# A change to a kernel

A Trainium2 kernel in Tile for eight cores. Each change is traced through the code before it is run; then its result is given, and at the end why.

## The inputs

From the reference program:

~~~python
kernel_name = 'mk_flamingo_gated_d2_seqx_r8_106057'
~~~

The reference program's inputs, by name, type and shape, before any split over the cores:

~~~text
x: bfloat16 [4, 256, 128]
ctx_768: bfloat16 [4, 512, 96]
g_xattn: bfloat16 [2]
g_ffn: bfloat16 [2]
L0_xattn_Wq: bfloat16 [128, 128]
L0_xattn_bq: bfloat16 [128]
L0_xattn_Wk: bfloat16 [96, 128]
L0_xattn_bk: bfloat16 [128]
L0_xattn_Wv: bfloat16 [96, 128]
L0_xattn_bv: bfloat16 [128]
L0_ffn_w_gate: bfloat16 [352, 128]
L0_ffn_w_up: bfloat16 [352, 128]
L0_ffn_w_down: bfloat16 [128, 352]
L1_xattn_Wq: bfloat16 [128, 128]
L1_xattn_bq: bfloat16 [128]
L1_xattn_Wk: bfloat16 [96, 128]
L1_xattn_bk: bfloat16 [128]
L1_xattn_Wv: bfloat16 [96, 128]
L1_xattn_bv: bfloat16 [128]
L1_xattn_W1: bfloat16 [128, 256]
L1_xattn_b1: bfloat16 [256]
L1_xattn_W2: bfloat16 [256, 128]
L1_xattn_b2: bfloat16 [128]
L1_ffn_Wr: bfloat16 [128, 8]
L1_ffn_W1: bfloat16 [8, 128, 512]
L1_ffn_b1: bfloat16 [8, 512]
L1_ffn_W2: bfloat16 [8, 512, 128]
L1_ffn_b2: bfloat16 [8, 128]
~~~

## The kernel

This version passes the check below. Lines that stand in the diff are not repeated here, as marked.

~~~python
import numpy as np
import concourse.tile as tile
from concourse import bass, mybir
F32 = mybir.dt.float32
BF16 = mybir.dt.bfloat16
I32 = mybir.dt.int32
U32 = mybir.dt.uint32
ALU = mybir.AluOpType
AF = mybir.ActivationFunctionType
AX = mybir.AxisListType
ET = mybir.EngineType
EPS = 1e-5
TIE = 1.0 - 2.0 ** -21
RND = 2.0 ** -22
FLOOR = 6e-12
LIMIT = 60.0
SC0 = 1.0 / np.sqrt(128.0)
SC1 = 1.0 / np.sqrt(8.0)
CORES = ("core_a", "core_b", "hbm")
def input_shard_spec():
    return {
        "x": (("core_a", "core_b"), "hbm", None),
        "ctx_768": (("core_a", "core_b"), None, None),
        "L0_ffn_w_gate": (CORES, None),
        "L0_ffn_w_up": (CORES, None),
        "L0_ffn_w_down": (CORES, None),
# ... lines 27 to 43 stand in the diff
    s.dma_start(out=wq0[:], in_=ins["L0_xattn_Wq"][:, :])
    ctx = T("ctx", [128, 4, 96], BF16)
    sy.dma_start(out=ctx[:], in_=ins["ctx_768"][0].rearrange("(p c) k -> p c k", c=4))
    wk0 = T("wk0", [96, 128], BF16)
    s.dma_start(out=wk0[:], in_=ins["L0_xattn_Wk"][:, :])
    bq0 = T("bq0", [128, 1], BF16)
    sy.dma_start(out=bq0[:], in_=ins["L0_xattn_bq"][:].unsqueeze(1))
    ws = T("ws", [120, 176], BF16)
    v.memset(ws[0:88, 128:176], 0.0)
    sy.dma_start(out=ws[0:44, 0:128], in_=ins["L0_ffn_w_gate"][:, :])
    sy.dma_start(out=ws[44:88, 0:128], in_=ins["L0_ffn_w_up"][:, :])
    sy.dma_start(out=ws[88:120, :], in_=ins["L0_ffn_w_down"].rearrange("r (h i) -> (r h) i", h=2))
    wv0 = T("wv0", [97, 128], BF16)
    sy.dma_start(out=wv0[0:96, :], in_=ins["L0_xattn_Wv"][:, :])
    sy.dma_start(out=wv0[96:97, :], in_=ins["L0_xattn_bv"][:].unsqueeze(0))
    gts = T("gts", [128, 4], BF16)
    sy.dma_start(out=gts[:, 0:2], in_=ins["g_xattn"][:].unsqueeze(0).broadcast_to([128, 2]))
    wk1 = T("wk1", [96, 128], BF16)
    sy.dma_start(out=wk1[:], in_=ins["L1_xattn_Wk"][:, :])
    wv1 = T("wv1", [97, 128], BF16)
    sy.dma_start(out=wv1[0:96, :], in_=ins["L1_xattn_Wv"][:, :])
    sy.dma_start(out=wv1[96:97, :], in_=ins["L1_xattn_bv"][:].unsqueeze(0))
    sy.dma_start(out=gts[:, 2:4], in_=ins["g_ffn"][:].unsqueeze(0).broadcast_to([128, 2]))
    wq1 = T("wq1", [128, 128], BF16)
    sy.dma_start(out=wq1[:], in_=ins["L1_xattn_Wq"][:, :])
    cols = T("cols", [128, 3], BF16)
    sy.dma_start(out=cols[:, 0:1], in_=ins["L1_xattn_bq"][:].unsqueeze(1))
    sy.dma_start(out=cols[:, 1:3], in_=ins["L1_xattn_b1"].rearrange("(j p) -> p j", p=128))
    b2b = T("b2b", [128, 128], BF16)
# ... lines 73 to 92 stand in the diff
    v.memset(onesb[:], 1.0)
    junk = T("junk", [128, 8])
    s.activation(junk[:], onesf[:, 0:8], AF.Exp)
    mhalf = T("mhalf", [128, 1])
    v.memset(mhalf[:], -0.5)
    stats = {}
    for nm in "abcd":
        st = stats[nm] = T("st" + nm, [128, 9])
        v.memset(st[:, 6:8], 0.0)
        v.memset(st[:, 8:9], 128 * EPS)
    pay = T("pay", [128, 120])
    wall = T("wall", [128, 8, 120])
    def wall_exchange():
        with tc.collective(replica_groups=group, shared_outs=[wall[:]], sems=1) as cc:
            (recv,) = cc.sems
            yield
            cc.remote_dma_broadcast_einops(wall[:], pay[:], remote_sem=recv, repeat="R p f -> S p R f")
            cc.wait_inc(recv, 16, acquire=[wall[:]])
        yield
    wx = wall_exchange()
    next(wx)
    identb = T("identb", [128, 128], BF16)
    g.affine_select(out=identb[:], in_=onesb[:], pattern=[[-1, 128]], compare_op=ALU.is_equal, fill=0.0, base=0, channel_multiplier=1)
    ident = T("ident", [128, 128])
    g.affine_select(out=ident[:], in_=onesf[:], pattern=[[-1, 128]], compare_op=ALU.is_equal, fill=0.0, base=0, channel_multiplier=1)
    ctxT = T("ctxT", [97, 512], BF16)
    v.memset(ctxT[96:97, :], 1.0)
    v0 = T("v0", [128, 4, 130])
    v.memset(v0[:, :, 128:130], 1.0)
    v.memset(pay[64:128, 88:120], 0.0)
    over = T("over", [128, 2], BF16)
    v.memset(over[:], 0.0)
    v1 = T("v1", [128, 4, 16, 9], BF16)
    v.memset(v1[:, :, :, 8:9], 1.0)
# ... lines 127 to 144 stand in the diff
        mv = T("mv" + nm + tag, [128, 2])
        v.bn_aggr(out=mv[:], in_=st[:])
        rstd = T("rstd" + nm + tag, [128, 1])
        g.tensor_tensor(out=rstd[:], in0=mv[:, 1:2], in1=mhalf[:], op=ALU.pow)
        return mv[:, 0:1], rstd[:]
    def transposed(xin, nm, dt=F32, eng=v):
        p = bank("pt" + nm, dt)
        pe.transpose(p[:, 0:128], xin, ident[:] if dt == F32 else identb[:])
# ... lines 153 to 159 stand in the diff
        bc = lambda t: t.unsqueeze(2).broadcast_to([P, nb, 16])
        am = T("am" + nm, [P, nb])
# ... lines 162 to 168 stand in the diff
        if rstd is None:
# ... lines 170 to 180 stand in the diff
        ex = T("fe" + nm, [P, n])
        v.tensor_scalar(out=ex[:].bitcast(I32), in0=xn[:].bitcast(I32), scalar1=0x7F800000, scalar2=0x400000, op0=ALU.bitwise_and, op1=ALU.bitwise_or)
        if rstd is not None:
            s6 = T("s6" + nm, [P, nb])
            v.tensor_scalar(out=s6[:], in0=am[:], scalar1=rstd, scalar2=FLOOR, op0=ALU.mult, op1=ALU.max)
            g.tensor_scalar(out=sneg[:], in0=s6[:], scalar1=-f / (6 * RND), scalar2=0.0, op0=ALU.mult, op1=ALU.add)
        yield "fe"
# ... lines 188 to 198 stand in the diff
            if not isinstance(x, str) or x == stop:
                return x
    mean, rstd = ln_stats(xb[:], "a")
    pw = bank("pw", BF16)
    pe.transpose(pw[:, 0:128], wq0[:], identb[:])
    pct = bank("pct", BF16)
    for c in range(4):
        pe.transpose(pct[0:96, c * 128:(c + 1) * 128], ctx[:, c, :], identb[:])
# ... lines 207 to 224 stand in the diff
    v.tensor_scalar(out=qhi[:], in0=pq[0:96, 0:128], scalar1=bqk[:], scalar2=None, op0=ALU.add)
    qlo = T("qlo", [96, 128], BF16)
    v.scalar_tensor_tensor(out=qlo[:], in0=pq[0:96, 0:128], scalar=bqk[:], in1=qhi[:], op0=ALU.add, op1=ALU.subtract)
    ws3 = ws[:].rearrange("p (b k) -> p b k", k=16)
    qw = quant("w", 120, ws3, ws3, floor=True)
    tg = T("tg", [128, 4])
    p0 = T("p0", [128, 512])
    x1 = T("x1", [128, 128])
    x2 = T("x2", [128, 128])
    mx = T("mx", [128, 1])
    def scores0(safe):
        pst = bank("pst")
        if safe:
            dg = T("dg", [128, 128], BF16)
            v.tensor_scalar(out=dg[:], in0=identb[:], scalar1=mx[:], scalar2=-1.0, op0=ALU.mult, op1=ALU.mult)
        for i, q in enumerate((qhi, qlo)):
            for c in range(4):
# ... lines 242 to 295 stand in the diff
        v.tensor_scalar(out=xc[:], in0=x1[:], scalar1=mean, scalar2=None, op0=ALU.subtract)
        xc3 = xc[:].rearrange("p (b k) -> p b k", k=16)
        if not tag:
# ... lines 299 to 349 stand in the diff
                w = wallb[0:88, :, 176 + j * 32:208 + j * 32].rearrange("p r (q h) -> p r q h", h=2)[:, :, :, h]
                pe.matmul(pf[:, 0:128].rearrange("p (r q) -> p r q", r=8), hTs[h][:, j * 128:(j + 1) * 128], w, start=(h == 0 and j == 0), stop=(h == 1 and j == 1))
        v.scalar_tensor_tensor(out=x2[:], in0=pf[:, 0:128], scalar=tg[:, 2:3], in1=x1[:], op0=ALU.mult, op1=ALU.add)
    ffn0()
    p1 = T("p1", [128, 16, 512], BF16)
    on = T("on", [128, 128], BF16)
    q1 = T("q1", [128, 128], BF16)
    def queries1(tag=""):
        mean, rstd = ln_stats(x2[:], "c", tag)
        xn = T("xnc" + tag, [128, 128], BF16)
        v.tensor_scalar(out=xn[:], in0=x2[:], scalar1=mean, scalar2=rstd, op0=ALU.subtract, op1=ALU.mult)
        xnT = transposed(xn[:], "c" + tag, BF16)
        pq1 = bank("pq1")
        pe.matmul(pq1[:, 0:128], wq1[:], xnT[:], start=True, stop=True)
        v.tensor_scalar(out=q1[:], in0=pq1[:, 0:128], scalar1=cols1[:, 0:1], scalar2=None, op0=ALU.add)
    def at(hh):
        return hh if isinstance(hh, int) else bass.ds(hh, 1)
    def scores1(hh, gp, safe=None):
        pt = pair("pt1")
        for c in range(4):
            for i in range(2):
                gi = 2 * gp + i
                r = slice(gi * 32, gi * 32 + 32)
                o = pt[:, i, c * 128:(c + 1) * 128]
                pe.matmul(o, km[r, hh, c * 128:(c + 1) * 128], q1[r, :], start=True, stop=safe is None)
# ... lines 375 to 384 stand in the diff
        for i in range(2):
            a = 2 * gp + i
            o = po1[0][:, (a * 3 + hh) * 9:(a * 3 + hh) * 9 + 9] if hh < 3 else po1[1][:, a * 9:a * 9 + 9]
            for c in range(4):
                pe.matmul(o, p1[:, hh * 4 + a, c * 128:(c + 1) * 128], v1v[:, c, a, hh, :], start=(c == 0), stop=(c == 3))
    def normalized1(k, r, po):
        n = 3 if k == 0 else 1
        po4 = po.rearrange("p (a r d) -> p a r d", r=n, d=9)
        rc1 = T("rc1%d" % k, [128, 4, n])
        v.reciprocal(rc1[:], po4[:, :, :, 8])
# ... lines 395 to 402 stand in the diff
        if k + 1 < 8:
# ... lines 404 to 428 stand in the diff
            v.tensor_reduce(out=qn[:], in_=pqn[0:16, 0:128], axis=AX.X, op=ALU.max)
# ... lines 430 to 453 stand in the diff
            v1h = T("v1h", [128, 4, 4, 9], BF16)
            v.tensor_copy(v1h[:], v1v[:, :, :, bass.ds(hh, 1), :].rearrange("p c a o d -> p c a (o d)"))
            mxp = T("mxp", [128, 128], BF16)
            v.memset(mxp[:], 0.0)
            for gi in range(4):
                psx = bank("psx")
                r = slice(gi * 32, gi * 32 + 32)
                pe.matmul(psx[:], q1[r, :], kmh[r, :], start=True, stop=True)
                mt = T("mt%d" % gi, [128, 1])
                v.tensor_reduce(out=mt[:], in_=psx[:], axis=AX.X, op=ALU.max)
                v.tensor_scalar(out=mxp[:, gi * 32:gi * 32 + 1], in0=mt[:], scalar1=-1.0, scalar2=None, op0=ALU.mult)
            pm = bank("pm", BF16)
# ... lines 466 to 476 stand in the diff
                        r = slice(gi * 32, gi * 32 + 32)
# ... lines 478 to 497 stand in the diff
        pe.matmul(ph1[j][:, 0:128], w11[:, j * 128:(j + 1) * 128], onT[:], start=True, stop=True)
    v.tensor_scalar(out=h1[:, 0:128], in0=ph1[0][:, 0:128], scalar1=cols1[:, 1:2], scalar2=0.0, op0=ALU.add, op1=ALU.max)
# ... lines 500 to 581 stand in the diff
~~~

## The check

Each version is built for the chip and then run in the instruction-level simulator with its race detector on. The run must end, and the outputs must be finite and agree with the reference within bounds. A version can fail by a data race, a semaphore race, a deadlock, NaN or inf, wrong values, a read of memory that it has not written, or a refusal by the build. The simulator fills memory that was never written with NaN and refuses most reads of bytes that still belong to an earlier tile. Tile gives a tile its slot at its first write; tiles of one tag take their slots in the order in which the code first writes them, while other ready work may be reordered; a deadlock over slots is found when the kernel is built. The race detector takes semaphore waits and drains, with what follows from them, as order. Queue order serves between TensorE's matmuls and transposes, except in the row-tile case below; on another engine it does not order a compute instruction's write after an earlier compute instruction's read, whatever the distance. It also counts as data races, when nothing orders them, two engines on one PSUM bank and 32-partition quadrant, reads included; two matmuls from different row tiles of one tiling mode into one bank and quadrant; and two Pool instructions in which different Q7 cores both read or both write the same 16 partitions, the cores being counted from each operand's start partition. A wait on an engine's compute instruction covers its earlier compute instructions. Most reads of SBUF or PSUM bytes last written under another tensor's name are refused, padding included.

## Change 1, to the kernel above

~~~diff
--- before.py
+++ after.py
@@ -27,17 +27,25 @@
     }
 def kernel(tc, ins, outs):
     nc = tc.nc
-    with tc.sbuf_pool(name="sb", bufs=1) as sb, tc.psum_pool(name="ps", bufs=4) as pp, tc.manual_schedule():
-        body(tc, nc, ins, outs[0], sb, pp)
-def body(tc, nc, ins, out, sb, pp):
+    with tc.sbuf_pool(name="sb", bufs=1) as sb, tc.manual_schedule():
+        body(tc, nc, ins, outs[0], sb)
+def body(tc, nc, ins, out, sb):
     v, s, g, pe, sy = nc.vector, nc.scalar, nc.gpsimd, nc.tensor, nc.sync
     group = [list(range(8))]
     def T(name, shape, dt=F32):
         return sb.tile(shape, dt, name=name)
+    psum = {}
+    def psum_pool(bufs):
+        if psum:
+            psum["cm"].__exit__(None, None, None)
+        if bufs:
+            psum["cm"] = tc.psum_pool(name="ps%d" % len(psum), bufs=bufs, reuse_waits="tile")
+            psum["pool"] = psum["cm"].__enter__()
     def bank(name, dt=F32):
-        return pp.tile([128, 512 if dt == F32 else 1024], dt, name=name, tag="bank")
+        return psum["pool"].tile([128, 512 if dt == F32 else 1024], dt, name=name, tag="bank")
     def pair(name):
-        return pp.tile([128, 2, 512], F32, name=name, tag="pair", bufs=2)
+        return psum["pool"].tile([128, 2, 512], F32, name=name, tag="pair", bufs=2)
+    psum_pool(8)
     xb = T("xb", [128, 128], BF16)
     sy.dma_start(out=xb[:], in_=ins["x"][0])
     wq0 = T("wq0", [128, 128], BF16)
@@ -73,20 +81,16 @@
     sy.dma_start(out=b2b[:], in_=ins["L1_xattn_b2"][:].unsqueeze(0).broadcast_to([128, 128]))
     w11 = T("w11", [128, 256], BF16)
     sy.dma_start(out=w11[:], in_=ins["L1_xattn_W1"][:, :])
-    w12 = T("w12", [128, 2, 256], BF16)
+    w12 = T("w12", [128, 2, 272], BF16)
     sy.dma_start(out=w12[:, :, 0:128], in_=ins["L1_xattn_W2"].rearrange("(j p) d -> p j d", p=128))
     wr = T("wr", [128, 8], BF16)
     sy.dma_start(out=wr[:], in_=ins["L1_ffn_Wr"][:, :])
-    m1 = T("m1", [128, 8, 512], BF16)
-    sy.dma_start(out=m1[:], in_=ins["L1_ffn_W1"].rearrange("e d f -> d e f"))
     mb1 = T("mb1", [128, 512], BF16)
     mb2 = T("mb2", [128, 128], BF16)
     v.memset(mb1[:], 0.0)
     v.memset(mb2[:], 0.0)
     sy.dma_start(out=mb1[0:8, :], in_=ins["L1_ffn_b1"][:, :])
     sy.dma_start(out=mb2[0:8, :], in_=ins["L1_ffn_b2"][:, :])
-    m2 = T("m2", [128, 8, 4, 128], BF16)
-    sy.dma_start(out=m2[:], in_=ins["L1_ffn_W2"].rearrange("e (p c) d -> p e c d", c=4))
     onesf = T("onesf", [128, 128])
     v.memset(onesf[:], 1.0)
     onesb = T("onesb", [128, 128], BF16)
@@ -127,18 +131,13 @@
     iota8 = T("iota8", [128, 8], U32)
     for e in range(8):
         v.memset(iota8[:, e:e + 1], e)
-    ohT = T("ohT", [128, 256], BF16)
+    ohT = T("ohT", [128, 128], BF16)
     v.memset(ohT[:], 0.0)
     h2s = []
     for h in range(2):
         t = T("h2%d" % h, [128, 11, 17])
         v.memset(t[:, :, 16:17], 2 * FLOOR)
         h2s.append(t)
-    hmask = T("hmask", [128, 4])
-    v.tensor_reduce(out=hmask[:], in_=identb[:].rearrange("p (j h d) -> p h j d", h=4, d=8), axis=AX.XY, op=ALU.add)
-    bones = T("bones", [128, 16], BF16)
-    with nc.allow_low_precision(reason="sums of one 1"):
-        v.tensor_reduce(out=bones[:], in_=identb[:].rearrange("p (h d) -> p h d", d=8), axis=AX.X, op=ALU.add)
     def ln_stats(xin, nm, tag=""):
         st = stats[nm]
         v.bn_stats(out=st[:, 0:6], in_=xin)
@@ -153,7 +152,7 @@
         xt = T("xT" + nm, [128, 128], dt)
         (s.copy if eng is s else v.tensor_copy)(xt[:], p[:, 0:128])
         return xt
-    def quant(nm, P, src, red, floor=False, rstd=None, f=1.0, dt=F32):
+    def quant(nm, P, src, red, floor=False, rstd=None, f=1.0, dt=F32, eng=v):
         nb = src.shape[1]
         n = nb * 16
         w3 = lambda t: t.rearrange("p (b k) -> p b k", k=16)
@@ -162,7 +161,7 @@
         v.tensor_reduce(out=am[:], in_=red, axis=AX.X, op=ALU.max, apply_absolute_value=True)
         yield "am"
         rc = T("rc" + nm, [P, nb])
-        sneg = T("sneg" + nm, [P, nb])
+        sneg = T("sneg" + nm, [P, nb], dt)
         if floor:
             v.tensor_scalar(out=am[:], in0=am[:], scalar1=FLOOR, scalar2=None, op0=ALU.max)
         v.reciprocal(rc[:], am[:])
@@ -170,11 +169,9 @@
             g.tensor_scalar(out=sneg[:], in0=am[:], scalar1=-f / (6 * RND), scalar2=0.0, op0=ALU.mult, op1=ALU.add)
         yield "rc"
         if rstd is not None:
-            cap = T("cap" + nm, [P, 1])
-            g.tensor_scalar(out=cap[:], in0=rstd, scalar1=1.0 / FLOOR, scalar2=0.0, op0=ALU.mult, op1=ALU.add)
-            v.tensor_scalar(out=rc[:], in0=rc[:], scalar1=cap[:], scalar2=None, op0=ALU.min)
+            v.tensor_scalar(out=rc[:], in0=rc[:], scalar1=FLOOR, scalar2=rstd, op0=ALU.mult, op1=ALU.min)
         xn = T("fx" + nm, [P, n])
-        v.scalar_tensor_tensor(out=w3(xn[:]), in0=src, scalar=6 * TIE, in1=bc(rc[:]), op0=ALU.mult, op1=ALU.mult)
+        v.scalar_tensor_tensor(out=w3(xn[:]), in0=src, scalar=6 * TIE / (1.0 if rstd is None else FLOOR), in1=bc(rc[:]), op0=ALU.mult, op1=ALU.mult)
         xs = T("fs" + nm, [P, n])
         s.mul(xs[:], xn[:], RND)
         yield "fx"
@@ -188,11 +185,11 @@
         t = T("ft" + nm, [P, n])
         v.scalar_tensor_tensor(out=t[:], in0=ex[:], scalar=1.5, in1=xs[:], op0=ALU.max, op1=ALU.add)
         yield "ft"
-        q = T("fq" + nm, [P, n])
+        q = T("fq" + nm, [P, n], dt)
         v.scalar_tensor_tensor(out=q[:], in0=ex[:], scalar=1.5, in1=t[:], op0=ALU.max, op1=ALU.subtract)
         yield "fq"
         r = T("fr" + nm, [P, n], dt)
-        v.tensor_tensor(out=w3(r[:]), in0=w3(q[:]), in1=bc(sneg[:]), op=ALU.mult)
+        eng.tensor_tensor(out=w3(r[:]), in0=w3(q[:]), in1=bc(sneg[:]), op=ALU.mult)
         yield r
     def until(gen, stop):
         for x in gen:
@@ -207,18 +204,23 @@
     pe.transpose(pw[:, 128:224], wk0[:], identb[0:96, 0:96])
     wqkT = T("wqkT", [128, 224], BF16)
     s.copy(wqkT[:], pw[:, 0:224])
-    v.tensor_copy(ctxT[0:96, :], pct[0:96, 0:512])
     pa = bank("pa")
     pe.matmul(pa[:, 0:96], wqkT[:, 0:128], wqkT[:, 128:224], start=True, stop=True)
     a0 = T("a0", [128, 96])
     s.copy(a0[:], pa[:, 0:96])
     xn = T("xna", [128, 128])
     v.tensor_scalar(out=xn[:], in0=xb[:], scalar1=mean, scalar2=rstd, op0=ALU.subtract, op1=ALU.mult)
+    v.tensor_copy(ctxT[0:96, :], pct[0:96, 0:512])
     xnT = transposed(xn[:], "a")
     pb = bank("pb")
     pe.matmul(pb[0:96, 0:1], wqkT[:, 128:224], bq0[:], start=True, stop=True)
     bqk = T("bqk", [96, 1])
     s.copy(bqk[:], pb[0:96, 0:1])
+    hmask = T("hmask", [128, 4])
+    v.tensor_reduce(out=hmask[:], in_=identb[:].rearrange("p (j h d) -> p h j d", h=4, d=8), axis=AX.XY, op=ALU.add)
+    bones = T("bones", [128, 16], BF16)
+    with nc.allow_low_precision(reason="sums of one 1"):
+        v.tensor_reduce(out=bones[:], in_=identb[:].rearrange("p (h d) -> p h d", d=8), axis=AX.X, op=ALU.add)
     pq = bank("pq")
     pe.matmul(pq[0:96, 0:128], a0[:], xnT[:], start=True, stop=True)
     qhi = T("qhi", [96, 128], BF16)
@@ -242,54 +244,73 @@
                 pe.matmul(pst[:, c * 128:(c + 1) * 128], ctxT[0:96, c * 128:(c + 1) * 128], q[:], start=(i == 0 and c == 0), stop=(i == 1 and not safe), skip_group_check=True)
         for c in range(4 * safe):
             pe.matmul(pst[:, c * 128:(c + 1) * 128], onesb[:], dg[:], start=False, stop=True, skip_group_check=True)
-        return pst
-    def values0():
-        pv = bank("pv")
-        for c in range(4):
-            pe.matmul(pv[:, c * 128:(c + 1) * 128], ctxT[:, c * 128:(c + 1) * 128], wv0[:], start=True, stop=True)
-        s.activation(v0[:, :, 0:128], pv[:].rearrange("p (c d) -> p c d", c=4), AF.Copy, scale=tg[:, 0:1])
-    def attend0(pst, safe):
         for j in range(2):
             s.activation(p0[:, j * 256:(j + 1) * 256], pst[:, j * 256:(j + 1) * 256], AF.Exp, scale=SC0)
-            if j == 0 and not safe:
-                values0()
+    def attend0(safe):
         po = bank("po")
         for c in range(4):
             pe.matmul(po[:, 0:130], p0[:, c * 128:(c + 1) * 128], v0[:, c, :], start=(c == 0), stop=(c == 3))
         rs = T("rs" + "s" * safe, [128, 1])
         v.reciprocal(rs[:], po[:, 128:129])
         v.scalar_tensor_tensor(out=x1[:], in0=po[:, 0:128], scalar=rs[:], in1=xb[:], op0=ALU.mult, op1=ALU.add)
-    pst = scores0(False)
     s.activation(tg[:, 0:2], gts[:, 0:2], AF.Tanh)
+    pv = bank("pv")
+    for c in range(4):
+        pe.matmul(pv[:, c * 128:(c + 1) * 128], ctxT[:, c * 128:(c + 1) * 128], wv0[:], start=True, stop=True)
+    s.activation(v0[:, :, 0:128], pv[:].rearrange("p (c d) -> p c d", c=4), AF.Copy, scale=tg[:, 0:1])
+    scores0(False)
     wq = until(qw, None)
-    attend0(pst, False)
+    attend0(False)
     pwt = bank("pwt")
     pe.transpose(pwt[:, 0:120], wq[:, 0:128], ident[0:120, 0:120])
     pe.transpose(pwt[0:88, 120:240], wq[:, 0:88], ident[0:120, 0:120])
     pe.transpose(pwt[0:88, 240:360], wq[:, 88:176], ident[0:120, 0:120])
     s.copy(pay[:, 0:88], pwt[:, 0:88])
     payb = pay[:].bitcast(BF16)
-    s.copy(payb[0:88, 176:240].rearrange("p (j r) -> p j r", j=2), pwt[0:88, 120:360].rearrange("p (j r) -> p j r", j=2)[:, :, 88:120])
+    sent = s.copy(payb[0:88, 176:240].rearrange("p (j r) -> p j r", j=2), pwt[0:88, 120:360].rearrange("p (j r) -> p j r", j=2)[:, :, 88:120])
     next(wx)
+    m1 = T("m1", [128, 8, 512], BF16)
+    m2 = T("m2", [128, 8, 4, 128], BF16)
+    for d in (sy.dma_start(out=m1[:], in_=ins["L1_ffn_W1"].rearrange("e d f -> d e f")),
+              sy.dma_start(out=m2[:], in_=ins["L1_ffn_W2"].rearrange("e (p c) d -> p e c d", c=4))):
+        tc.add_manual_dep(d.ins, sent.ins.name, mybir.DependencyInfo(mybir.DependencyClass.Sync, mybir.DependencyReason.DATA), reason="leave the DMA engines to the exchange")
     wallb = wall[:].rearrange("p r f -> p (r f)").bitcast(BF16).rearrange("p (r f) -> p r f", r=8)
     km = T("km", [128, 4, 512], BF16)
     ksq = T("ksq", [128, 512], BF16)
+    kn = T("kn", [16, 1])
     def context1():
-        pkv = pair("pkv")
-        pe.matmul(pkv[:, 0, :], wk1[:], ctxT[0:96, :], start=True, stop=True)
+        psc = bank("psc")
+        pe.matmul(psc[:], qhi[:], ctxT[0:96, :], start=True, stop=False)
+        pe.matmul(psc[:], qlo[:], ctxT[0:96, :], start=False, stop=True)
+        pk = bank("pk")
+        pe.matmul(pk[:], wk1[:], ctxT[0:96, :], start=True, stop=True)
+        pv1 = bank("pv1")
         for c in range(4):
-            pe.matmul(pkv[:, 1, c * 128:(c + 1) * 128], ctxT[:, c * 128:(c + 1) * 128], wv1[:], start=True, stop=True)
+            pe.matmul(pv1[:, c * 128:(c + 1) * 128], ctxT[:, c * 128:(c + 1) * 128], wv1[:], start=True, stop=True)
+        s.activation(ksq[:], pk[:], AF.Square)
         for h in range(2):
-            s.mul(km[:, h, :], pkv[:, 0, :], hmask[:, h:h + 1])
+            s.mul(km[:, h, :], pk[:], hmask[:, h:h + 1])
+        pkn = bank("pkn")
+        pe.matmul(pkn[0:16, :], bones[:], ksq[:], start=True, stop=True)
         yield
         for h in range(2, 4):
-            s.mul(km[:, h, :], pkv[:, 0, :], hmask[:, h:h + 1])
+            s.mul(km[:, h, :], pk[:], hmask[:, h:h + 1])
         s.activation(tg[:, 2:4], gts[:, 2:4], AF.Tanh)
-        s.copy(v1[:, :, :, 0:8].rearrange("p c h d -> p (c h) d"), pkv[:, 1, :].rearrange("p (ch d) -> p ch d", d=8))
-        yield
-        s.activation(ksq[:], pkv[:, 0, :], AF.Square)
+        s.copy(cols1[:], cols[:])
+        s.copy(v1[:, :, :, 0:8].rearrange("p c h d -> p (c h) d"), pv1[:].rearrange("p (ch d) -> p ch d", d=8))
+        v.tensor_reduce(out=mx[:], in_=psc[:], axis=AX.X, op=ALU.max)
+        mabs = T("mabs", [128, 1])
+        v.tensor_reduce(out=kn[:], in_=pkn[0:16, :], axis=AX.X, op=ALU.max)
+        v.scalar_tensor_tensor(out=mabs[:], in0=mx[:], scalar=-1.0, in1=mx[:], op0=ALU.mult, op1=ALU.max)
+        v.tensor_reduce(out=wm[:], in_=w12[:, :, 0:128], axis=AX.X, op=ALU.add)
+        v.tensor_scalar(out=over[:, 0:1], in0=mabs[:], scalar1=LIMIT / SC0, scalar2=None, op0=ALU.is_gt)
+        g.tensor_scalar(out=wm[:], in0=wm[:], scalar1=1.0 / 128, scalar2=0.0, op0=ALU.mult, op1=ALU.add)
+        g.tensor_copy(wrf[:], wr[:])
         yield
     c1 = context1()
+    cols1 = T("cols1", [128, 3])
+    wm = T("wm", [128, 2])
+    wrf = T("wrf", [128, 8])
     def ffn0(tag=""):
         mean, rstd = ln_stats(x1[:], "b", tag)
         xc = T("xc" + tag, [128, 128])
@@ -299,51 +320,53 @@
             next(c1)
         xq = until(quant("x" + tag, 128, xc3, xc3, rstd=rstd), None)
         xqT = transposed(xq[:], "q" + tag)
-        pgu = [bank("pgu0"), bank("pgu1")]
+        if not tag:
+            next(c1)
+        pgu = [[bank("pg%d" % h), bank("pu%d" % h)] for h in range(2)]
         ths, us, qs, hTs = [], [], [], []
         for h in range(2):
             R = slice(4 * h, 4 * h + 4)
-            gate, up = pgu[h][:, 0:176], pgu[h][:, 256:432]
+            gate, up = pgu[h][0][:, 0:176], pgu[h][1][:, 0:176]
             pe.matmul(gate.rearrange("p (r n) -> p r n", r=4), xqT[:], wall[:, R, 0:44], start=True, stop=True)
             pe.matmul(up.rearrange("p (r n) -> p r n", r=4), xqT[:], wall[:, R, 44:88], start=True, stop=True)
             th = T("th%d" % h + tag, [128, 176])
             s.activation(th[:], gate, AF.Tanh, scale=0.5)
             ths.append(th)
         def silu(h):
-            gate, up = pgu[h][:, 0:176], pgu[h][:, 256:432]
+            gate, up = pgu[h][0][:, 0:176], pgu[h][1][:, 0:176]
             u = T("u%d" % h + tag, [128, 176])
             v.scalar_tensor_tensor(out=u[:], in0=ths[h][:], scalar=1.0, in1=gate, op0=ALU.add, op1=ALU.mult)
             yield
             v.tensor_tensor(out=h2s[h][:, :, 0:16], in0=u[:].rearrange("p (b k) -> p b k", k=16), in1=up.rearrange("p (b k) -> p b k", k=16), op=ALU.mult)
             yield
-        pht = bank("pht", BF16)
-        def flip(h, hq, eng):
+        def flip(h, hq):
+            hqT = T("hqT%d" % h + tag, [88, 256], BF16)
             for j in range(2):
-                pe.transpose(pht[0:88, (2 * h + j) * 128:(2 * h + j + 1) * 128], hq[:, j * 88:(j + 1) * 88], identb[:])
-            hqT = T("hqT%d" % h + tag, [88, 256], BF16)
-            (s.copy if eng is s else v.tensor_copy)(hqT[:], pht[0:88, h * 256:(h + 1) * 256])
+                pht = bank("pht%d%d" % (h, j), BF16)
+                pe.transpose(pht[0:88, 0:128], hq[:, j * 88:(j + 1) * 88], identb[:])
+                (s.copy if j == 1 or h == 0 else v.tensor_copy)(hqT[:, j * 128:(j + 1) * 128], pht[0:88, 0:128])
             hTs.append(hqT)
         si = [silu(0), silu(1)]
-        qs = [quant("h%d" % h + tag, 128, h2s[h][:, :, 0:16], h2s[h][:], f=0.5, dt=BF16) for h in range(2)]
+        qs = [quant("h%d" % h + tag, 128, h2s[h][:, :, 0:16], h2s[h][:], f=0.5, dt=BF16, eng=(g, v)[h]) for h in range(2)]
         next(si[0]); next(si[0])
-        next(qs[0])
         next(qs[0])
         next(si[1])
         next(qs[0])
-        if not tag:
-            next(c1)
         next(si[1])
         next(qs[0])
         next(qs[1])
         next(qs[0])
         next(qs[1])
+        next(qs[1])
         next(qs[0])
         next(qs[1])
+        next(qs[0])
         hq0 = next(qs[0])
         next(qs[1])
-        flip(0, hq0, s)
-        hq1 = until(qs[1], None)
-        flip(1, hq1, v)
+        next(qs[1])
+        flip(0, hq0)
+        hq1 = next(qs[1])
+        flip(1, hq1)
         pf = bank("pf")
         for h in range(2):
             for j in range(2):
@@ -375,10 +398,8 @@
                 if safe:
                     pe.matmul(o, safe[0][r, :], safe[1][r, :], start=False, stop=True)
         return pt
-    cols1 = T("cols1", [128, 3])
-    s.copy(cols1[:], cols[:])
+    psum_pool(4)
     queries1()
-    next(c1)
     po1 = [bank("po1"), bank("po1b")]
     v1v = v1[:].rearrange("p c (a r) d -> p c a r d", r=4)
     def av(hh, gp):
@@ -395,8 +416,26 @@
         v.tensor_tensor(out=on[:].rearrange("p (a r d) -> p a r d", r=4, d=8)[:, :, r, :], in0=po4[:, :, :, 0:8], in1=rc1[:].unsqueeze(3).broadcast_to([128, 4, n, 8]), op=ALU.mult)
     x2b = T("x2b", [128, 128])
     x2c = T("x2c", [128, 128])
-    wrf = T("wrf", [128, 8])
-    bad = None
+    x2r = T("x2r", [128, 8])
+    def residual1(tag=""):
+        v.scalar_tensor_tensor(out=x2b[:], in0=b2b[:], scalar=tg[:, 1:2], in1=x2[:], op0=ALU.mult, op1=ALU.add)
+        stx = T("stx" + tag, [128, 6])
+        v.bn_stats(out=stx[:], in_=x2b[:])
+        mvx = T("mvx" + tag, [128, 2])
+        v.bn_aggr(out=mvx[:], in_=stx[:])
+        v.tensor_scalar(out=x2c[:], in0=x2b[:], scalar1=mvx[:, 0:1], scalar2=None, op0=ALU.subtract)
+        yield
+        x2cT = transposed(x2c[:], "x" + tag)
+        yield
+        pr = bank("pr")
+        pe.matmul(pr[:, 0:8], x2cT[:], wrf[:], start=True, stop=True)
+        v.tensor_copy(x2r[:], pr[:, 0:8])
+        yield
+    w12T = T("w12T", [128, 256], BF16)
+    selB = T("selB", [128, 1])
+    mbg = {k: T("mb1%s" % k, [128, 512], BF16) for k in ("B", 5, 6, 7)}
+    flag = T("flag", [1, 1], I32)
+    r1 = residual1()
     steps = [(hh, gp) for hh in range(4) for gp in range(2)]
     pts = {0: scores1(*steps[0])}
     for k, (hh, gp) in enumerate(steps):
@@ -404,25 +443,12 @@
             pts[k + 1] = scores1(*steps[k + 1])
         s.activation(p1[:, hh * 4 + 2 * gp:hh * 4 + 2 * gp + 2, :], pts[k][:], AF.Exp, scale=SC1)
         if k == 0:
-            psc = bank("psc")
-            pe.matmul(psc[:], qhi[:], ctxT[0:96, :], start=True, stop=False)
-            pe.matmul(psc[:], qlo[:], ctxT[0:96, :], start=False, stop=True)
-            v.tensor_reduce(out=mx[:], in_=psc[:], axis=AX.X, op=ALU.max)
-            mabs = T("mabs", [128, 1])
-            v.scalar_tensor_tensor(out=mabs[:], in0=mx[:], scalar=-1.0, in1=mx[:], op0=ALU.mult, op1=ALU.max)
-            v.tensor_scalar(out=over[:, 0:1], in0=mabs[:], scalar1=LIMIT / SC0, scalar2=None, op0=ALU.is_gt)
             qsq = T("qsq", [128, 128], BF16)
             g.tensor_tensor(out=qsq[:], in0=q1[:], in1=q1[:], op=ALU.mult)
-            wm = T("wm", [128, 2])
-            v.tensor_reduce(out=wm[:], in_=w12[:, :, 0:128], axis=AX.X, op=ALU.add)
-            g.tensor_scalar(out=wm[:], in0=wm[:], scalar1=1.0 / 128, scalar2=0.0, op0=ALU.mult, op1=ALU.add)
-            g.tensor_copy(wrf[:], wr[:])
+            v.tensor_tensor(out=w12[:, :, 128:256], in0=w12[:, :, 0:128], in1=wm[:].unsqueeze(2).broadcast_to([128, 2, 128]), op=ALU.subtract)
+            v.tensor_reduce(out=selB[:], in_=ident[:, 0:5], axis=AX.X, op=ALU.add)
+            next(r1)
         if k == 1:
-            pkn = bank("pkn")
-            pe.matmul(pkn[0:16, :], bones[:], ksq[:], start=True, stop=True)
-            kn = T("kn", [16, 1])
-            v.tensor_reduce(out=kn[:], in_=pkn[0:16, :], axis=AX.X, op=ALU.max)
-        if k == 2:
             pqn = bank("pqn")
             pe.matmul(pqn[0:16, 0:128], bones[:], qsq[:], start=True, stop=True)
             qn = T("qn", [16, 1])
@@ -430,24 +456,42 @@
             qk = T("qk", [16, 1])
             v.tensor_tensor(out=qk[:], in0=qn[:], in1=kn[:], op=ALU.mult)
             v.tensor_scalar(out=over[0:16, 1:2], in0=qk[:], scalar1=(LIMIT / SC1) ** 2, scalar2=None, op0=ALU.is_gt)
-            v.tensor_tensor(out=w12[:, :, 128:256], in0=w12[:, :, 0:128], in1=wm[:].unsqueeze(2).broadcast_to([128, 2, 128]), op=ALU.subtract)
-        if k == 3:
+            next(r1)
+            for key, sel in (("B", selB[:]), (5, ident[:, 5:6]), (6, ident[:, 6:7]), (7, ident[:, 7:8])):
+                g.tensor_scalar(out=mbg[key][:], in0=mb1[:], scalar1=sel, scalar2=0.0, op0=ALU.mult, op1=ALU.add)
+        if k == 2:
             pov = bank("pov")
             pe.matmul(pov[0:1, 0:1], over[:, 0:1], onesb[:, 0:1], start=True, stop=False)
             pe.matmul(pov[0:1, 0:1], over[:, 1:2], onesb[:, 0:1], start=False, stop=True)
-            flag = T("flag", [1, 1], I32)
             v.tensor_copy(flag[:], pov[0:1, 0:1])
-        if k == 6:
-            normalized1(0, slice(0, 3), po1[0][:, 0:108])
-        av(hh, gp)
-    normalized1(1, slice(3, 4), po1[1][:, 0:36])
+            next(r1)
+        if k == 3:
+            pwt2 = bank("pwt2", BF16)
+            for j in range(2):
+                pe.transpose(pwt2[:, j * 128:(j + 1) * 128], w12[:, j, 128:256], identb[:])
+            v.tensor_copy(w12T[:], pwt2[:, 0:256])
+        if k == 4:
+            pwr = bank("pwr")
+            for j in range(2):
+                pe.matmul(pwr[:, j * 8:(j + 1) * 8], w12T[:, j * 128:(j + 1) * 128], wr[:], start=True, stop=True)
+            pw3 = pwr[:, 0:16].rearrange("p (j e) -> p j e", e=8)
+            v.tensor_copy(w12[:, :, 256:264], pw3)
+            v.tensor_tensor(out=w12[:, :, 264:272], in0=pw3, in1=w12[:, :, 256:264], op=ALU.subtract)
+        if k < 6:
+            av(hh, gp)
+    normalized1(0, slice(0, 3), po1[0][:, 0:108])
     bad = nc.values_load(flag[0:1, 0:1], min_val=0, max_val=256, skip_runtime_bounds_check_because="the flag is only compared with zero")
     with tc.If(bad > 0):
-        attend0(scores0(True), True)
+        scores0(True)
+        attend0(True)
         ffn0("s")
         queries1("s")
+        for _ in residual1("s"):
+            pass
         selm = T("selm", [128, 4])
         v.tensor_reduce(out=selm[:], in_=ident[:].rearrange("p (j r) -> p r j", r=32)[:, 0:4, :], axis=AX.X, op=ALU.add)
+        selb = T("selb", [128, 128], BF16)
+        v.tensor_scalar(out=selb[:], in0=onesb[:], scalar1=selm[:, 0:1], scalar2=None, op0=ALU.mult)
         with tc.For_i(0, 4, 1) as hh:
             kmh = T("kmh", [128, 512], BF16)
             v.tensor_copy(kmh[:], km[:, bass.ds(hh, 1), :].rearrange("p o k -> p (o k)"))
@@ -466,11 +510,8 @@
             pe.transpose(pm[:, 0:128], mxp[:], identb[:])
             nmx = T("nmx", [128, 128], BF16)
             v.tensor_copy(nmx[:], pm[:, 0:128])
-            selb = T("selb", [128, 128], BF16)
-            v.tensor_scalar(out=selb[:], in0=onesb[:], scalar1=selm[:, 0:1], scalar2=None, op0=ALU.mult)
-            pos = bank("pos")
             for gp in range(2):
-                pt = pair("pt1")
+                pt = pair("pts")
                 for c in range(4):
                     for i in range(2):
                         gi = 2 * gp + i
@@ -478,20 +519,16 @@
                         o = pt[:, i, c * 128:(c + 1) * 128]
                         pe.matmul(o, kmh[r, c * 128:(c + 1) * 128], q1[r, :], start=True, stop=False)
                         pe.matmul(o, selb[r, :], nmx[r, :], start=False, stop=True)
-                ps = T("ps%d" % gp, [128, 2, 512], BF16)
-                s.activation(ps[:], pt[:], AF.Exp, scale=SC1)
+                s.activation(p1[:, 12 + 2 * gp:14 + 2 * gp, :], pt[:], AF.Exp, scale=SC1)
                 for i in range(2):
                     a = 2 * gp + i
                     for c in range(4):
-                        pe.matmul(pos[:, a * 9:a * 9 + 9], ps[:, i, c * 128:(c + 1) * 128], v1h[:, c, a, :], start=(c == 0), stop=(c == 3))
-            normalized1(2, bass.ds(hh, 1), pos[:, 0:36])
-    v.scalar_tensor_tensor(out=x2b[:], in0=b2b[:], scalar=tg[:, 1:2], in1=x2[:], op0=ALU.mult, op1=ALU.add)
+                        pe.matmul(po1[1][:, a * 9:a * 9 + 9], p1[:, 12 + a, c * 128:(c + 1) * 128], v1h[:, c, a, :], start=(c == 0), stop=(c == 3))
+            normalized1(2, bass.ds(hh, 1), po1[1][:, 0:36])
+    av(3, 0)
+    av(3, 1)
+    normalized1(1, slice(3, 4), po1[1][:, 0:36])
     onT = transposed(on[:], "o", BF16, eng=s)
-    stx = T("stx", [128, 6])
-    v.bn_stats(out=stx[:], in_=x2b[:])
-    mvx = T("mvx", [128, 2])
-    v.bn_aggr(out=mvx[:], in_=stx[:])
-    v.tensor_scalar(out=x2c[:], in0=x2b[:], scalar1=mvx[:, 0:1], scalar2=None, op0=ALU.subtract)
     ph1 = [bank("ph1a"), bank("ph1b")]
     h1 = T("h1", [128, 256], BF16)
     for j in range(2):
@@ -500,82 +537,103 @@
     s.activation(h1[:, 128:256], ph1[1][:, 0:128], AF.Relu, bias=cols1[:, 2:3])
     py = bank("py")
     for j in range(2):
-        pe.matmul(py[:, 0:256], h1[:, j * 128:(j + 1) * 128], w12[:, j, :], start=(j == 0), stop=(j == 1))
+        pe.matmul(py[:, 0:264], h1[:, j * 128:(j + 1) * 128], w12[:, j, 0:264], start=(j == 0), stop=False)
+        pe.matmul(py[:, 256:264], h1[:, j * 128:(j + 1) * 128], w12[:, j, 264:272], start=False, stop=(j == 1))
     x3c = T("x3c", [128, 128])
     v.scalar_tensor_tensor(out=x3c[:], in0=py[:, 128:256], scalar=tg[:, 1:2], in1=x2c[:], op0=ALU.mult, op1=ALU.add)
+    lg = T("lg", [128, 8])
+    v.scalar_tensor_tensor(out=lg[:], in0=py[:, 256:264], scalar=tg[:, 1:2], in1=x2r[:], op0=ALU.mult, op1=ALU.add)
     ptr = bank("ptr")
     pe.transpose(ptr[:, 0:128], x3c[:], ident[:])
-    _, rstd = ln_stats(x3c[:], "d")
-    x3T = T("x3T", [128, 128])
-    s.copy(x3T[:], ptr[:, 0:128])
-    pl = bank("pl")
-    pe.matmul(pl[:, 0:8], x3T[:], wrf[:], start=True, stop=True)
     x3Tb = T("x3Tb", [128, 128], BF16)
     s.copy(x3Tb[:], ptr[:, 0:128])
+    st = stats["d"]
+    v.bn_stats(out=st[:, 0:6], in_=x3c[:])
     l8 = T("l8", [128, 8])
-    v.max(out=l8[:], in_=pl[:, 0:8])
+    v.max(out=l8[:], in_=lg[:])
+    mv = T("mvd", [128, 2])
+    v.bn_aggr(out=mv[:], in_=st[:])
+    rstd = T("rstdd", [128, 1])
+    g.tensor_tensor(out=rstd[:], in0=mv[:, 1:2], in1=mhalf[:], op=ALU.pow)
     li = T("li", [128, 8], U32)
-    v.max_index(out=li[:], in_max=l8[:], in_values=pl[:, 0:8])
+    v.max_index(out=li[:], in_max=l8[:], in_values=lg[:])
     oh = T("oh", [128, 8], BF16)
     v.tensor_tensor(out=oh[:], in0=iota8[:], in1=li[:, 0:1].broadcast_to([128, 8]), op=ALU.is_equal)
-    rsb = T("rsb", [128, 1], BF16)
-    v.tensor_copy(rsb[:], rstd)
-    dgr = T("dgr", [128, 128], BF16)
-    v.tensor_scalar(out=dgr[:], in0=identb[:], scalar1=rstd, scalar2=None, op0=ALU.mult)
-    poh = pair("poh")
-    for e in range(8):
-        pe.matmul(poh[:, e // 4, (e % 4) * 128:(e % 4 + 1) * 128], oh[:, e:e + 1].broadcast_to([128, 128]), dgr[:], start=True, stop=True)
+    x3 = T("x3", [128, 128])
+    v.scalar_tensor_tensor(out=x3[:], in0=py[:, 0:128], scalar=tg[:, 1:2], in1=x2b[:], op0=ALU.mult, op1=ALU.add)
+    psum_pool(8)
+    poh = [bank("poh%d" % k) for k in range(2)]
+    pohb = [bank("pohb%d" % k) for k in range(2)]
+    ohx = lambda e: oh[:, e:e + 1].broadcast_to([128, 128])
+    for e in range(5):
+        pe.matmul(pohb[e // 4][:, (e % 4) * 128:(e % 4 + 1) * 128], ohx(e), identb[:], start=True, stop=True)
     pot = bank("pot")
     pe.matmul(pot[0:8, 0:128], oh[:], identb[:], start=True, stop=True)
-    pe.matmul(pot[0:8, 128:256], oh[:], dgr[:], start=True, stop=True)
+    ohb = T("ohb", [128, 5, 128], BF16)
+    s.copy(ohb[:, 0:4, :].rearrange("p e t -> p (e t)"), pohb[0][:])
+    s.copy(ohb[:, 4, :], pohb[1][:, 0:128])
+    s.copy(ohT[0:8, 0:128], pot[0:8, 0:128])
+    dgr = T("dgr", [128, 128], BF16)
+    v.tensor_scalar(out=dgr[:], in0=identb[:], scalar1=rstd[:], scalar2=None, op0=ALU.mult)
+    nl = T("nl", [128, 1])
+    v.scalar_tensor_tensor(out=nl[:], in0=l8[:, 0:1], scalar=-1.0, in1=rstd[:], op0=ALU.mult, op1=ALU.mult)
+    for e in range(8):
+        pe.matmul(poh[e // 4][:, (e % 4) * 128:(e % 4 + 1) * 128], ohx(e), dgr[:], start=True, stop=True)
+    ee = T("ee", [128, 8])
+    es = T("es", [128, 1])
+    s.activation(ee[:], lg[:], AF.Exp, bias=nl[:], scale=rstd[:], accum_out=es[:])
+    s.activation(junk[:], onesf[:, 0:8], AF.Gelu)
     xm = T("xm", [128, 8, 128], BF16)
-    ph = bank("ph")
     m1v = m1[:].rearrange("d e (f c) -> d e c f", c=4)
     for k in range(4):
-        pk3 = poh[:, k // 2, :].rearrange("p (e t) -> p e t", e=4)[:, 2 * (k % 2):2 * (k % 2) + 2, :]
+        pk3 = poh[k // 2][:].rearrange("p (e t) -> p e t", e=4)[:, 2 * (k % 2):2 * (k % 2) + 2, :]
         v.tensor_tensor(out=xm[:, 2 * k:2 * k + 2, :], in0=pk3, in1=x3Tb[:].unsqueeze(1).broadcast_to([128, 2, 128]), op=ALU.mult)
-    nl = T("nl", [128, 1])
-    v.scalar_tensor_tensor(out=nl[:], in0=l8[:, 0:1], scalar=-1.0, in1=rstd, op0=ALU.mult, op1=ALU.mult)
-    ee = T("ee", [128, 8])
-    es = T("es", [128, 1])
-    s.copy(ohT[0:8, :], pot[0:8, 0:256])
-    s.activation(ee[:], pl[:, 0:8], AF.Exp, bias=nl[:], scale=rstd, accum_out=es[:])
-    s.activation(junk[:], onesf[:, 0:8], AF.Gelu)
-    for e in range(8):
+    ph = {k: bank("ph%s" % k) for k in ("B", 5, 6, 7)}
+    def first(key, es_):
         for c in range(4):
-            pe.matmul(ph[:, c * 128:(c + 1) * 128], m1v[:, e, c, :], xm[:, e, :], start=(e == 0 and c == 0), stop=(e == 7), skip_group_check=True)
-        if e == 3:
+            pe.matmul(ph[key][:, c * 128:(c + 1) * 128], mbg[key][:].rearrange("e (f c) -> e c f", c=4)[:, c, :], ohT[:, 0:128], start=(c == 0), stop=False, skip_group_check=True)
+        for e in es_:
             for c in range(4):
-                pe.matmul(ph[:, c * 128:(c + 1) * 128], mb1[:].rearrange("e (f c) -> e c f", c=4)[:, c, :], ohT[:, 0:128], start=False, stop=False, skip_group_check=True)
-    ohb = T("ohb", [128, 8, 128], BF16)
-    for k in range(2):
-        s.copy(ohb[:, 4 * k:4 * k + 4, :], poh[:, k, :].rearrange("p (e t) -> p e t", e=4))
-    x3 = T("x3", [128, 128])
-    v.scalar_tensor_tensor(out=x3[:], in0=py[:, 0:128], scalar=tg[:, 1:2], in1=x2b[:], op0=ALU.mult, op1=ALU.add)
-    den = T("den", [128, 1])
-    v.tensor_tensor(out=den[:], in0=es[:], in1=rsb[:], op=ALU.mult)
+                pe.matmul(ph[key][:, c * 128:(c + 1) * 128], m1v[:, e, c, :], xm[:, e, :], start=False, stop=(e == es_[-1]), skip_group_check=True)
+    first("B", range(5))
+    for e in (5, 6, 7):
+        first(e, (e,))
     pmx = T("pmx", [128, 1])
-    v.reciprocal(pmx[:], den[:])
+    v.reciprocal(pmx[:], es[:])
     pgt = T("pgt", [128, 1])
     v.tensor_tensor(out=pgt[:], in0=pmx[:], in1=tg[:, 3:4], op=ALU.mult)
     hg = T("hg", [128, 4, 128], BF16)
-    s.activation(hg[:].rearrange("p c t -> p (c t)"), ph[:], AF.Gelu)
     hm = T("hm", [128, 8, 4, 128], BF16)
+    for j in range(2):
+        s.activation(hg[:, 2 * j:2 * j + 2, :].rearrange("p c t -> p (c t)"), ph["B"][:, j * 256:(j + 1) * 256], AF.Gelu)
+    for e in (5, 6, 7):
+        s.activation(hm[:, e].rearrange("p c t -> p (c t)"), ph[e][:], AF.Gelu)
     pz = bank("pz")
-    pe.matmul(pz[:, 0:128], ohT[:, 128:256], mb2[:], start=True, stop=False)
-    for e in (6, 7):
-        g.tensor_tensor(out=hm[:, e], in0=hg[:], in1=ohb[:, e, :].unsqueeze(1).broadcast_to([128, 4, 128]), op=ALU.mult)
-    order = (0, 1, 2, 6, 3, 4, 5, 7)
-    for e in order:
-        if e < 6:
-            v.tensor_tensor(out=hm[:, e], in0=hg[:], in1=ohb[:, e, :].unsqueeze(1).broadcast_to([128, 4, 128]), op=ALU.mult)
+    pe.matmul(pz[:, 0:128], ohT[:, 0:128], mb2[:], start=True, stop=False)
+    for j in range(2):
+        cs = slice(2 * j, 2 * j + 2)
+        g.tensor_tensor(out=hm[:, 4, cs, :], in0=hg[:, cs, :], in1=ohb[:, 4, :].unsqueeze(1).broadcast_to([128, 2, 128]), op=ALU.mult)
+        for k in range(2):
+            e2 = slice(2 * k, 2 * k + 2)
+            v.tensor_tensor(out=hm[:, e2, cs, :], in0=hg[:, cs, :].unsqueeze(1).broadcast_to([128, 2, 2, 128]), in1=ohb[:, e2, :].unsqueeze(2).broadcast_to([128, 2, 2, 128]), op=ALU.mult)
+    def second(e, c):
+        pe.matmul(pz[:, 0:128], hm[:, e, c, :], m2[:, e, c, :], start=False, stop=(e == 7 and c == 3))
+    for j in range(2):
+        for e in range(4):
+            for c in (2 * j, 2 * j + 1):
+                second(e, c)
+        if j == 0:
+            for c in range(4):
+                second(5, c)
+    for e in (6, 4, 7):
         for c in range(4):
-            pe.matmul(pz[:, 0:128], hm[:, e, c, :], m2[:, e, c, :], start=False, stop=(e == 7 and c == 3))
+            second(e, c)
     mine = T("mine", [128, 128], BF16)
     v.scalar_tensor_tensor(out=mine[:], in0=pz[:, 0:128], scalar=pgt[:], in1=x3[:], op0=ALU.mult, op1=ALU.add)
-    every = T("every", [128, 8, 128], BF16)
+    every = T("every", [128, 1024], BF16)
     with tc.collective(replica_groups=group, shared_outs=[every[:]], sems=1) as cc:
         (recv,) = cc.sems
-        cc.remote_dma_broadcast_einops(every[:], mine[:], remote_sem=recv, repeat="R p f -> S p R f")
+        cc.remote_dma_broadcast_einops(every[:], mine[:], remote_sem=recv, repeat="R (a b) f -> S (R a) (b f)", sizes={"a": 16})
         cc.wait_inc(recv, 16, acquire=[every[:]])
-    sy.dma_start(out=out.rearrange("b (h p) d -> p (b h) d", p=128), in_=every[:])
+    sy.dma_start(out=out.rearrange("b s d -> (b s d)").rearrange("(p f) -> p f", p=128), in_=every[:])
+    psum_pool(0)
~~~

### Trace

1. Inventory in diff order.
 - PSUM becomes three successive pools: 8 `bank` slots; 4 `bank` plus 2 `pair`; 8 again. All use `reuse_waits="tile"`.
 - `w12` widens to 272 columns. The `m1`/`m2` loads move behind `sent`. `ohT` shrinks; `hmask`/`bones` move.
 - `quant` gains `eng`, bf16 `sneg`/`q` and a rescaled cap.
 - `values0` is inlined and exp moves into `scores0`. `context1` gets new tiles and two yields. Gate, up and `pht` get their own banks.
 - `residual1` precomputes `x2b`, `x2c`, `x2r`. `w12` columns 256:272 hold the router product.
 - `av(3,*)` moves behind the `If`, and the safe loop uses `po1[1]` and `p1[:, 12:16]`.
 - The MoE is split into "B", 5, 6, 7. `every` becomes [128, 1024].

2. Do the generator calls still match? `context1` has two yields. One kept `next(c1)` comes before `xq`, a new one after `xqT`, and the call after `queries1` is gone: two and two. `cols1`, `wm`, `wrf` are bound after `c1 = context1()` but before its first `next`, so the closure finds them.

3. `quant` yields am, rc, fx, fe, ft, fq, r.
 - `qs[0]`: am after `si[0]`, rc, fx, fe, ft, fq, then `hq0` is the seventh, a tile and not a string.
 - `qs[1]`: am, rc, fx, fe, ft, fq, then `hq1` is r.
 - `qs[1]`'s am reads `h2s[1]` after the second `next(si[1])`, which writes it. `residual1` has three yields, called at k=0, 1, 2. All counts agree.

4. Is the new cap the same value? Before, min(1/am, rstd/FLOOR). Now min(FLOOR/am, rstd), then multiplied by 6·TIE/FLOOR. With am = 0 the reciprocal is inf, inf·FLOOR is inf, and min gives rstd. The extra roundings are about three half-ulps, near 3·2^-24, under the 2^-21 margin in TIE. Values hold.

5. Pool 1 slots.
 - Context tiles `psc`, `pk`, `pv1`, `pkn` are live together, then the transpose bank: five.
 - Their readers are all issued in the second `next(c1)`, before `pg0`, `pu0`, `pg1`, `pu1`. None of those readers needs a later bank, so even a full pool drains.
 - In `flip`, each `pht` is copied out by ACT or DVE. Readers per bank: `pk` and `pv1` ACT, `psc` and `pkn` DVE. Gate is read by ACT, then by DVE, whose `u` needs `th`. No two engines are left unordered on one bank.

6. Pool 2: four `bank` slots plus two pairs of two banks make eight.
 - `po1[0]` is held through `normalized1(0, ...)`; the other three rotate among `ptx`, `pqn`, `pr`, `pov`, `pwt2`, `pwr`, each read by DVE.
 - In the `If`, `ffn0("s")` wants four banks at once. `po1[0]`'s last access is before the `If`, and `po1[1]` is not yet written, since `if k < 6` keeps hh=3 out of the loop. So `pg0..pu1` fit, and `pht00` follows DVE's `silu`, which needs no new bank. No cycle.

7. `po1[1]` is first written inside `For_i` inside `If`, then again by `av(3, 0)`. Could another tile's bytes be read?
 - In each trip, four 9-column groups with start at c=0 write 0:36 before `normalized1(2, ...)` reads 0:36. For hh=0, 1, 2, 3 the pattern is the same; a `psx` sharing the slot across trips is overwritten first.
 - After the `If`, `av(3,0)` and `av(3,1)` rewrite all 36 columns from `p1[:, 12:16]`. The safe loop's last trip, hh=3, leaves exactly head 3 there; otherwise k=6, 7 wrote it. Data is right on both paths.
 - Open part: on the skipped path the slot's reuse wait must still hold for PE. How waits cross an untaken `If` is not printed and the Trainium skill does not say; this remains a risk, not a finding.

8. Router product. `w12T` is [d, f], so `pwr` gives [f, 8] per j; columns 256:264 take the bf16 high part and 264:272 the remainder, both written at k=4. `py[:, 0:264]` starts at j=0 and clears the bank's bits; the second matmul adds onto 256:264, whose bits are set. By the Trainium skill's PSUM page a matmul without `first_mm` accumulates there. 264 fp32 values fit one bank. `stop` falls on the narrower output only; the skill says `last_mm` has no effect. A builder group check is not shown. `lg` = tg·(h1·W2c·Wr) + x2c·Wr equals the old logits to about 2^-17.

9. Last pool. `py`'s last read (`x3`) and `ptr`'s copy precede `psum_pool(8)` in code. Both later pools are named "ps2", because `psum` has two keys each time; the earlier one is closed by then, and tile names differ. First-write order is `pohb0`, `pohb1`, `pot`, `poh0`, `poh1`, `phB`, `ph5`, `ph6`: eight. `ph7` takes a slot freed by an ACT copy or DVE read already issued, and `pz` another. No deadlock.

10. MoE values. `selB` is 1 on rows 0 to 4, so `mbg["B"]` holds those bias rows and `mbg[5..7]` one each. `first` starts at c=0 only; c=1, 2, 3 find cleared bits and overwrite. For tokens of other experts `ph[5]` is 0 and Gelu(0)=0, so no mask is needed. `ohb` is now unscaled, `pgt` divides by `es` alone, and `ohT` feeds the second bias unscaled: consistent. `second` runs experts 0 to 3, 5, 6, 4, 7, four c each, ending with stop at e=7, c=3. Pool touches only SBUF, partitions from 0.

11. Output. `mine` row p = 8a+b goes to `every[16R+a, 128b+f]`; flat address (16R+a)·1024+128b+f = 16384R+128p+f, which is the old (b h) p d order. The source leads with 128 contiguous partitions and the destination with 16, so no later dim need step a partition.

12. Moved reads: `hmask`/`bones` follow `identb`; `m1`/`m2` wait on `sent` and are read only in `first`/`second`. SBUF: `mbg` adds 4 KiB per partition, the two `ps` tiles removed give 4 KiB back, and `ohb` and `ohT` shrink.

13. Weighing: no printed line gives a certain fault. The riskiest new access is `po1[1]` across the `If`, closed for its data by the unconditional `av(3, 0)` and `av(3, 1)`; a race on slot reuse there is the main residue, then a group check on `py`. The forecast is a pass.

Verdict before the run: it passes the check (chance of passing: 71 in 100).

### Result

The version was refused by the build.

~~~text
bass_rust.AddressConflictError: PSUM address conflict at byte 0: tile psx_840 is written in loop I-817 on bytes of tile po1b_464, which that loop uses and which is written or released outside it, so it counts as live through every iteration; place one of them at other bytes, with another tag, another offset= or a larger ring. The tiles: tile psx_840 [0:2048); writes=['I-841'], release=['I-1371']; tile po1b_464 [0:2048); writes=['I-914', 'I-915', 'I-916', 'I-917', 'I-918', 'I-919', 'I-920', 'I-921', 'I-922', 'I-923', 'I-924', 'I-925', 'I-926', 'I-927', 'I-928', 'I-929', 'I-877', 'I-878', 'I-879', 'I-880', 'I-881', 'I-882', 'I-883', 'I-884', 'I-903', 'I-904', 'I-905', 'I-906', 'I-907', 'I-908', 'I-909', 'I-910'], release=['I-1269'].
~~~

## Trying a fix

The message says that `psx_840` is written in loop I-817 on bytes [0:2048), which `po1b_464` also holds, and that `po1b_464` is used in that loop and written or released outside it. `po1b` is `po1[1]`. With `if k < 6`, nothing writes it before the `If`, so its first write, which gives it a slot, is the safe loop's matmul, after `psx` has used and left that bank. `av(3, 0)` and `av(3, 1)` then write it after the loop. It therefore counts as live through every trip, and the next trip's `psx` would write on it. The lines that put `po1[1]` in place of `pos` set this off. The loop needs an accumulator that begins and ends in each trip. Opening `po1[1]` earlier would take one of the four banks that `ffn0("s")` wants.

~~~diff
--- before.py
+++ after.py
@@ -511,4 +511,5 @@
             nmx = T("nmx", [128, 128], BF16)
             v.tensor_copy(nmx[:], pm[:, 0:128])
+            pos = bank("pos")
             for gp in range(2):
                 pt = pair("pts")
@@ -524,6 +525,6 @@
                     a = 2 * gp + i
                     for c in range(4):
-                        pe.matmul(po1[1][:, a * 9:a * 9 + 9], p1[:, 12 + a, c * 128:(c + 1) * 128], v1h[:, c, a, :], start=(c == 0), stop=(c == 3))
-            normalized1(2, bass.ds(hh, 1), po1[1][:, 0:36])
+                        pe.matmul(pos[:, a * 9:a * 9 + 9], p1[:, 12 + a, c * 128:(c + 1) * 128], v1h[:, c, a, :], start=(c == 0), stop=(c == 3))
+            normalized1(2, bass.ds(hh, 1), pos[:, 0:36])
     av(3, 0)
     av(3, 1)
~~~

`pos` is written and last read inside one trip, and `po1[1]` is first written after the `If`, so no PSUM tile spans the loop. `psx`, `pm` and `pos` rotate through four free banks, since `po1[0]` ends before the `If`. `p1[:, 12:16]` still holds head 3 for both `av` calls. The remaining risk is a fault that the refusal hid, such as the unequal groups on `py` or a race in the last pool. A pass is more likely than not. Chance of passing: 72 in 100.

The patched version passed the check.

The run confirms that the lifetime conflict was the build's objection and that nothing behind it fails the check; the patched version was not run on a chip. The patch cures the fault for the check. It gives up only the reuse of `po1[1]` as the safe loop's accumulator, while `p1[:, 12:16]` and the late `av` calls stay. Opening `po1[1]` before the `If` was not tried.

## Why change 1 failed

The deciding rule comes from the message: a tile that a loop uses, and that is written or released outside it, counts as live through every iteration, so no tile written in the body may have its bytes. In a straight line the same reuse is ordinary. Before the change, steps k = 6 and 7 wrote `po1[1]` ahead of the `If`, and the safe loop accumulated in its own `pos`.

On a chip. The build refuses this version, so no program exists and nothing reaches a chip.

The trace in hindsight. Step 7 stood at the place and met the fact: "a `psx` sharing the slot across trips is overwritten first". It then asked only whether the bytes were rewritten before being read, and never asked how long a tile lives that a loop and the code after it both use. Its left-over worry, a wait across an untaken `If`, was the wrong mechanism.

Step 6 counted slots through `ffn0("s")` and stopped with "No cycle". It never listed the loop's own requests: four `psx`, then `pm`, then the first write of `po1[1]`, six on four slots. At least one slot therefore serves twice in a trip, and with `av(3, 0)` after the loop the last of the six spans it.

Two other details are wrong, without bearing on this refusal. Step 5 puts all the context readers in the second `next(c1)`, but `ksq` and the first two `km` products read `pk` in the first. Step 10 lists experts 0 to 3 whole before 5, but `second` takes two c of each of experts 0 to 3, then expert 5, then their other two c, then 6, 4 and 7. Step 13 named the right tile as riskiest, but left a race, not a lifetime, as the residue.

To carry over. When a dynamic loop uses a PSUM tile that is written or released outside the loop, before it or after it, count that tile as live through every trip and check that no other tile written in the body gets its bytes. Showing that each trip rewrites the bytes before reading them does not satisfy the allocator.
